# A change to a kernel

A Trainium2 kernel in raw Bass for eight cores. Each change is traced through the code before it is run; then its result is given, and at the end why.

## The inputs

The reference program's inputs, by name, type and shape, before any split over the cores:

~~~text
x: float32 [2, 256, 512]
ctx_2048: float32 [2, 4096, 512]
mask_1xSxS2_ff0: float32 [1, 256, 4096]
L0_xattn_Wq: float32 [512, 2048]
L0_xattn_bq: float32 [2048]
L0_xattn_Wk: float32 [512, 512]
L0_xattn_bk: float32 [512]
L0_xattn_Wv: float32 [512, 512]
L0_xattn_bv: float32 [512]
L0_xattn_Wo: float32 [2048, 512]
L0_xattn_qn_w: float32 [128]
L0_xattn_kn_w: float32 [128]
L0_attn_wq: float32 [512, 512]
L0_attn_wk: float32 [512, 512]
L0_attn_wv: float32 [512, 512]
L0_attn_wo: float32 [512, 512]
L0_attn_lambda_q1: float32 [16]
L0_attn_lambda_k1: float32 [16]
L0_attn_lambda_q2: float32 [16]
L0_attn_lambda_k2: float32 [16]
L0_attn_subln_w: float32 [32]
L0_ffn_w_gate_up: float32 [4096, 512]
L0_ffn_w_proj: float32 [512, 2048]
~~~

## The kernel

This version passes the check below. Parts that the changes do not touch are left out, as marked.

~~~python
from contextlib import ExitStack
import concourse.bass as bass
from concourse import mybir
F32 = mybir.dt.float32
F32R = mybir.dt.float32r
BF16 = mybir.dt.bfloat16
ALU = mybir.AluOpType
ACT = mybir.ActivationFunctionType
AX = mybir.AxisListType
P = 128
BANK = 512
B, S, D = 2, 256, 512
SE = 4096
NH, NKV, HD = 16, 4, 128
GROUP = NH // NKV
DC = D // P
QT = S // P
CORES = 8
SHARE = CORES // B
ROWS = S // SHARE
LN_EPS = 1e-5
PARTS = 4
ER = SE // PARTS
ET = ER // P
ECH = ER // BANK
UNITS = NKV * QT
USC = ECH * GROUP
SCORES = UNITS * USC
STEPS = UNITS * ET
LEAD = USC + GROUP + 2
HUGE = 3.0e38
DH, DE = 16, 32
DHEADS = D // DE
HC = P // DE
LAMBDA_INIT = 0.8 - 0.6 * 2.718281828459045 ** (-0.3 * 12)
H = 4 * D
QG = 64
NG = D // QG
GU_PIECES = 2 * H // P
PIECES = GU_PIECES + DC * (H // BANK)
FT = H // P
FFN_EPS = 2.0 ** -23
class Memory:
    def __init__(self, nc, ctx, tag):
        self.nc, self.ctx, self.tag = nc, ctx, tag
        self.sems = []
        ctx.callback(self.clear)
    def clear(self):
        if self.sems:
            self.nc.clear_and_free_semaphores(self.sems)
            self.nc.all_engine_barrier()
    def sb(self, name, shape, dt=F32):
        return self.ctx.enter_context(self.nc.sbuf_tensor(f"{self.tag}_{name}", shape, dt))
    def ps(self, name, shape=(P, BANK), dt=F32):
        return self.ctx.enter_context(self.nc.psum_tensor(f"{self.tag}_{name}", list(shape), dt))
    def sem(self, name):
        self.sems.append(self.nc.alloc_semaphore(f"{self.tag}_{name}"))
        return self.sems[-1]
def f32(ap):
    return ap.bitcast(F32)
# ... lines 61 to 63 left out
    def ternary(step):
        for what, lag in ternary_lag.items():
            i, early = divmod(step - lag, 4)
            if early == 0 and 0 <= i < PIECES:
                order.append((what, 0, i))
# ... lines 69 to 75 left out
    def add(part, text):
        for word in text.split():
            order.append((word[0], part, int(word[1:])))
    exponentials = (0, 1, 3, 4)
    for part in range(PARTS):
# ... lines 81 to 123 left out
def cross_attention_stage(nc, ident, ident16, neghalf, headeps, ones, p, mask_sb, o, tw, ins, q_dram, ternary_dram,
                          dw, dw_in, diff_inputs):
    d_kT, d_v, d_qm, fold, subs = diff_inputs
    x_dram, context, mask, Wq, bq, Wkv, bk, bv, Wo, ffn_w = (
        ins[n] for n in ("x", "context", "mask", "Wq", "bq", "Wkv", "bk", "bv", "Wo", "ffn_w"))
    order = cross_order()
    with ExitStack() as ctx:
        m = Memory(nc, ctx, "x")
        kT_hi = m.sb("kT_hi", [P, NKV, ER], F32R)
        kT_lo = m.sb("kT_lo", [P, NKV, ER], F32R)
        v_hi = m.sb("v_hi", [P, ET, BANK], F32R)
        v_lo = m.sb("v_lo", [P, ET, BANK], F32R)
# ... lines 136 to 142 left out
        bk_sb = m.sb("bk", [P, BANK])
        bv_sb = m.sb("bv", [P, NKV])
        nw = m.sb("nw", [P, 2])
        qscale = m.sb("qscale", [P, 2])
# ... lines 147 to 152 left out
        qrs = m.sb("qrs", [P, GROUP])
        c_in = m.sb("c_in", [P, 2, D])
        cT_hi = m.sb("cT_hi", [P, 3, DC, P], F32R)
        cT_lo = m.sb("cT_lo", [P, 3, DC, P], F32R)
        taken = [ROWS + 1]
        def take(*shape):
            n = shape[0] * (shape[1] if len(shape) > 1 else 1)
            taken[0] += n
            a = tw[:, taken[0] - n:taken[0]]
            return a if len(shape) == 1 else a.rearrange("p (a b) -> p a b", b=shape[1])
        lam, prod, dots, lexp, ldiff, factor, sub, half1, half, fold1, d_stats, d_mv, d_veps, d_rstd = (
            take(*shape) for shape in ((4, DH), (2, DH), (2,), (2,), (1,), (1,), (1,), (2 * HC,), (2 * HC,), (ROWS,),
                                       (QT, 6), (QT, 2), (QT,), (QT,)))
        d_xn = c_in
        d_xT = o[:, 2 * QT:3 * QT, :].rearrange("p t n -> p (t n)").rearrange("p (c n) -> p c n", c=DC)
        quarter = [p[:, i // 2, i % 2 * 2:i % 2 * 2 + 2].rearrange("p r e -> p (r e)")
                   .rearrange("p (c n) -> p c n", c=DC) for i in range(4)]
        w_raw = [quarter[0], quarter[2]]
        wq_raw = {1: quarter[1], 2: quarter[3], 3: quarter[0], 0: quarter[2]}
        xT_hi, xT_lo = ([a[:, t, :].rearrange("p (c n) -> p c n", c=DC) for t in range(QT)] for a in (pT_hi, pT_lo))
        wq_hi, wq_lo = ((a[:, DC:2 * DC, :], b[:, :, BANK:2 * BANK]) for a, b in ((v_hi, kT_hi), (v_lo, kT_lo)))
        bq_sb = mask_sb.rearrange("p t e -> p (t e)")
        x, xn, qb, qn = (o[:, 2 * i:2 * i + 2] for i in range(4))
        wo_raw = c_in
        oF_hi, oF_lo = cT_hi[:, 0].rearrange("p c n -> p (c n)"), cT_lo[:, 0].rearrange("p c n -> p (c n)")
        kb = m.sb("kb", [P, BANK])
        kn = m.sb("kn", [P, BANK])
        ssq = m.sb("ssq", [P, NKV])
        var = m.sb("var", [P, NKV])
        rs = m.sb("rs", [P, NKV])
        max_old = m.sb("max_old", [P, UNITS, GROUP])
        max_mid = m.sb("max_mid", [P, UNITS, GROUP])
        max_new = m.sb("max_new", [P, UNITS, GROUP])
        total = m.sb("total", [P, UNITS, GROUP])
        rtotal = m.sb("rtotal", [P, UNITS, GROUP])
        beta = m.sb("beta", [P, UNITS, GROUP])
        part_sum = m.sb("part_sum", [P, 2, GROUP])
        diff = m.sb("diff", [P, 2, GROUP])
        alpha = m.sb("alpha", [P, 2, GROUP])
        tw16 = m.sb("tw16", [P, 3, BANK], BF16)
        tsign = m.sb("tsign", [P, BANK], BF16)
        tabs = m.sb("tabs", [P, NG])
        tscale = m.sb("tscale", [P, 2, NG], BF16)
        tlimit = m.sb("tlimit", [P, NG])
        tbig = m.sb("tbig", [P, BANK], BF16)
        that = m.sb("that", [P, BANK], BF16)
        tr = m.sb("tr", [P, BANK], BF16)
        trT = m.sb("trT", [P, 2, BANK], BF16)
        ps_s = [m.ps(f"ps_s{i}") for i in range(2)]
        ps_pT = [m.ps(f"ps_pT{i}") for i in range(2)]
        ps_oT = m.ps("ps_oT")
        ps_k = m.ps("ps_k")
        ps_v = m.ps("ps_v")
        ps_turn = m.ps("ps_turn")
        d_ps_q = (ps_s[1], ps_oT)
        d_ps_k = (ps_pT[0], ps_s[1])
        d_ps_v = (ps_pT[1], ps_turn)
        ps_y = (ps_k, ps_v)
        w_in = [[m.sem(f"w_in{i}_{c}") for c in range(DC)] for i in range(2)]
        wo_in = m.sem("wo_in")
        bk_in = m.sem("bk_in")
        bv_in = m.sem("bv_in")
        cleared = m.sem("cleared")
        ready = m.sem("ready")
        x_in = [m.sem(f"x_in{t}") for t in range(QT)]
        wq_in = [m.sem(f"wq_in{g}") for g in range(NKV)]
        bq_in = m.sem("bq_in")
        nw_in = m.sem("nw_in")
        stats_done = m.sem("stats_done")
        mv_done = m.sem("mv_done")
        veps_done = m.sem("veps_done")
        rstd_done = m.sem("rstd_done")
        xn_done = m.sem("xn_done")
        xT_ps = m.sem("xT_ps")
        xT_hi_done = m.sem("xT_hi_done")
        xT_lo_done = m.sem("xT_lo_done")
        wq_hi_done = m.sem("wq_hi_done")
        wq_lo_done = m.sem("wq_lo_done")
        scale_done = m.sem("scale_done")
        q_ps = m.sem("q_ps")
        qb_done = m.sem("qb_done")
        qssq_done = m.sem("qssq_done")
        qvar_done = m.sem("qvar_done")
        qrs_done = m.sem("qrs_done")
        qn_done = m.sem("qn_done")
        qT_ps = m.sem("qT_ps")
        q_hi_done = m.sem("q_hi_done")
        q_lo_done = m.sem("q_lo_done")
        q_stored = [m.sem(f"q_stored{i}") for i in range(2)]
        x_again = m.sem("x_again")
        w_hi_done = m.sem("w_hi_done")
        w_lo_done = m.sem("w_lo_done")
        ctx_in = [m.sem(f"ctx_in{i}") for i in range(2)]
        mask_in = m.sem("mask_in")
        q_in = [m.sem(f"q_in{i}") for i in range(2)]
        cT_hi_done = m.sem("cT_hi_done")
        cT_lo_done = m.sem("cT_lo_done")
        k_ps = m.sem("k_ps")
        kb_done = m.sem("kb_done")
        ssq_done = m.sem("ssq_done")
        var_done = m.sem("var_done")
        rs_done = m.sem("rs_done")
        kn_done = m.sem("kn_done")
        kT_ps = m.sem("kT_ps")
        kT_hi_done = m.sem("kT_hi_done")
        kT_lo_done = m.sem("kT_lo_done")
        v_ps = m.sem("v_ps")
        v_hi_done = m.sem("v_hi_done")
        v_lo_done = m.sem("v_lo_done")
        s_ps = m.sem("s_ps")
        scored = m.sem("scored")
        exp_done = m.sem("exp_done")
        pT_ps = m.sem("pT_ps")
        pT_hi_done = m.sem("pT_hi_done")
        pT_lo_done = m.sem("pT_lo_done")
        pv_done = m.sem("pv_done")
        oT_done = m.sem("oT_done")
        oN_ps = m.sem("oN_ps")
# ... lines 271 to 317 left out
        def heads(a):
            return a.rearrange("p (h d) -> p h d", d=HD)
        def over_heads(a):
            return a.unsqueeze(2).to_broadcast([P, GROUP, HD])
        def grouped(a):
            return a.rearrange("p (g k) -> p g k", k=QG)
        def over_group(a):
            return a.unsqueeze(2).to_broadcast([P, NG, QG])
        @block.sync
        def _(sp):
            def load_context(tile):
                if tile < PARTS * ET:
                    if tile >= 2:
                        sp.wait_ge(cT_lo_done, tile - 1)
                    sp.dma_start(c_in[:, tile % 2, :], context[tile].rearrange("p c n -> p (c n)"))\
                      .then_inc(ctx_in[tile % 2], 16)
            def load_queries(n):
                if n < PARTS * UNITS:
                    sp.wait_ge(s_ps, (n - 1) * USC)
                    if n < 4:
                        sp.wait_ge(q_stored[n % 2], UNITS // 2 * 16)
                    sp.dma_start(f32(q[:, n % 2]), q_dram[n % UNITS].rearrange("a p n -> p a n"))\
                      .then_inc(q_in[n % 2], 16)
            def load_mask(part):
                if part >= 1:
                    sp.wait_ge(scored, part * SCORES)
                else:
                    sp.wait_ge(qb_done, UNITS)
                for t in range(QT):
                    sp.dma_start(mask_sb[:, t, :], mask[t * P:(t + 1) * P, part * ER:(part + 1) * ER])\
                      .then_inc(mask_in, 16)
            def load_ternary(k):
                if k < PIECES:
                    if k >= 1:
                        sp.wait_ge(tw16_done, k)
                    sp.dma_start(tw[:, :], ffn_w[k]).then_inc(tw_in, 16)
            def load_output_weights(pair):
                sp.wait_ge(cT_lo_done, PARTS * ET)
                sp.wait_ge(w_lo_done, 2 * DC + 2 * pair)
                sp.dma_start(wo_raw[:, :, :], Wo[pair]).then_inc(wo_in, 16)
            load_context(0)
            for c in range(DC):
                sp.dma_start(w_raw[0][:, c, :], Wkv[0, :, c, :]).then_inc(w_in[0][c], 16)
            sp.dma_start(bk_sb[:, :], bk.partition_broadcast(P)).then_inc(bk_in, 16)
            load_context(1)
            for c in range(DC):
                sp.dma_start(w_raw[1][:, c, :], Wkv[1, :, c, :]).then_inc(w_in[1][c], 16)
            load_context(2)
            for t in range(QT):
                sp.dma_start(x[:, t, :], x_dram[t]).then_inc(x_in[t], 16)
            def load_query_bias(g):
                cols = slice(g * BANK, (g + 1) * BANK)
                sp.dma_start(bq_sb[:, cols], bq[cols].partition_broadcast(P)).then_inc(bq_in, 16)
            sp.dma_start(wq_raw[1], Wq[1]).then_inc(wq_in[1], 16)
            load_query_bias(1)
            load_context(3)
            sp.dma_start(nw[:, 0:1], ins["qn_w"].rearrange("(p a) -> p a", a=1)).then_inc(nw_in, 16)
            sp.dma_start(nw[:, 1:2], ins["kn_w"].rearrange("(p a) -> p a", a=1)).then_inc(nw_in, 16)
            sp.dma_start(bv_sb[:, :], bv).then_inc(bv_in, 16)
            sp.dma_start(wq_raw[2], Wq[2]).then_inc(wq_in[2], 16)
            load_query_bias(2)
            sp.wait_ge(w_lo_done, DC)
            sp.dma_start(wq_raw[3], Wq[3]).then_inc(wq_in[3], 16)
            load_query_bias(3)
            sp.wait_ge(w_lo_done, 2 * DC)
            sp.dma_start(wq_raw[0], Wq[0]).then_inc(wq_in[0], 16)
            load_query_bias(0)
            load_ternary(0)
            for what, part, i in order:
                if what == "C":
                    if part * ET + i >= 2:
                        load_context(part * ET + i + 2)
                elif what == "Y":
                    sp.wait_ge(q_lo_done, i + 1)
                    sp.dma_start(q_dram[(i + QT) % UNITS].rearrange("a p n -> p a n"), f32(q[:, i % 2]))\
                      .then_inc(q_stored[i % 2], 16)
                elif what == "I":
                    load_mask(0)
                elif what == "S" and i % USC == USC - 1:
                    load_queries(part * UNITS + i // USC + 2)
                    if i == SCORES - 1 and part + 1 < PARTS:
                        load_mask(part + 1)
                    if i == SCORES - 1 and part == PARTS - 1:
                        sp.wait_ge(scored, PARTS * SCORES)
                        sp.dma_start(dw[0], ins["dweights"][0]).then_inc(dw_in[0], 16)
                        sp.wait_ge(tr_done, PIECES)
                        for k in range(4):
                            sp.dma_start(lam[:, k, :], ins["lambdas"][k].partition_broadcast(P))\
                              .then_inc(d_small_in, 16)
                        sp.dma_start(sub, ins["subln_w"]).then_inc(d_small_in, 16)
                elif what == "X" and part * ET + i == PARTS * ET - 1:
                    load_output_weights(0)
                elif what == "Qa":
                    load_ternary(i + 1)
                elif what == "Qf":
                    sp.wait_ge(trT_done, i + 1)
                    sp.dma_start(ternary_dram[i], trT[:, i % 2, :]).then_inc(t_stored[i % 2], 16)
                elif what == "P" and i % 2 == 1 and i + 1 < NH:
                    load_output_weights((i + 1) // 2)
                elif what == "O" and i == 2 * QT - 1:
                    sp.wait_ge(oF_ps, 2 * QT)
                    for t in range(QT):
                        sp.dma_start(o[:, QT + t, :], x_dram[t]).then_inc(x_again, 16)
                elif what == "T" and part == PARTS - 1 and i == STEPS - ET - 1:
# ... lines 422 to 427 left out
        def _(pe):
            turn_free = []
            v_free = []
            def wait_free(free, sem, count):
                for waited in free:
                    pe.wait_ge(*waited)
                free[:] = [(sem, count)]
            def keep_busy(n):
                for _ in range(n):
                    nc.tensor.matmul(ps_oT[:, 0:P], ident16[:, :], ident16[:, :], start=True, stop=True)
            def project(tile, ps, slot, done):
                pe.wait_ge(cT_lo_done, tile + 1)
                n = 0
                for c in range(DC):
                    if tile == 0:
                        if slot == 0 and c >= 1:
                            keep_busy(14)
                        pe.wait_ge(w_lo_done, slot * DC + c + 1)
                    for a, w in ((cT_hi, w_hi), (cT_hi, w_lo), (cT_lo, w_hi)):
                        last = nc.tensor.matmul(ps[:, :], a[:, tile % 3, c, :], w[slot][:, c, :],
                                                start=(n == 0), stop=(n == 3 * DC - 1))
                        n += 1
                last.then_inc(done, 1)
            for what, part, i in order:
# ... lines 452 to 492 left out
                elif what == "V":
                    wait_free(v_free, v_lo_done, part * ET + i + 1)
                    project(part * ET + i, ps_v, 1, v_ps)
                elif what == "X":
                    tile = part * ET + i
                    pe.wait_ge(kn_done, tile + 1)
                    wait_free(turn_free, kT_lo_done, tile + 1)
                    for g in range(NKV):
                        last = nc.tensor.transpose(ps_turn[:, g * P:(g + 1) * P], kn[:, g * HD:(g + 1) * HD],
                                                   ident[:, :])
# ... lines 503 to 566 left out
                elif what == "Z":
# ... lines 568 to 574 left out
                    for r in range(GROUP):
                        for k, (a, w) in enumerate(((oF_hi, w_hi), (oF_hi, w_lo), (oF_lo, w_hi))):
                            last = nc.tensor.matmul(ps_y[t][:, :], a[:, r * P:(r + 1) * P], w[g % 2][:, r, :],
                                                    start=(g == 0 and r == 0 and k == 0),
                                                    stop=(g == NKV - 1 and r == GROUP - 1 and k == 2))
                    last.then_inc(y_ps, 1)
                elif what == "b":
# ... lines 582 to 623 left out
        def _(act):
            def split(slot):
                for c in range(DC):
                    act.wait_ge(w_in[slot][c], 16)
                    nc.scalar.copy(w_hi[slot][:, c, :], w_raw[slot][:, c, :]).then_inc(w_hi_done, 1)
            for what, part, i in order:
# ... lines 630 to 635 left out
                elif what == "w":
                    act.wait_ge(wq_in[(i + 1) % NKV], 16)
                    if i >= 2:
                        act.wait_ge(q_ps, (i - 1) * QT)
                    for c in range(DC):
                        nc.scalar.copy(wq_hi[i % 2][:, c, :], wq_raw[(i + 1) % NKV][:, c, :]).then_inc(wq_hi_done, 1)
                elif what == "G":
                    act.wait_ge(qb_done, i + 1)
# ... lines 644 to 660 left out
                elif what == "C":
                    tile = part * ET + i
                    act.wait_ge(ctx_in[tile % 2], (tile // 2 + 1) * 16)
                    if tile >= 3:
                        act.wait_ge(v_ps, tile - 2)
                    nc.scalar.copy(cT_hi[:, tile % 3].rearrange("p c n -> p (c n)"), c_in[:, tile % 2, :])\
                      .then_inc(cT_hi_done, 1)
                elif what == "V":
                    tile = part * ET + i
                    act.wait_ge(v_ps, tile + 1)
                    if part >= 1:
                        act.wait_ge(pv_done, part * STEPS - ET + i + 1)
                    nc.scalar.copy(v_hi[:, i, :], ps_v[:, :]).then_inc(v_hi_done, 1)
                elif what == "X":
# ... lines 675 to 678 left out
                    nc.scalar.copy(kT_hi[:, :, i * P:(i + 1) * P],
                                   ps_turn[:, :].rearrange("p (g n) -> p g n", g=NKV)).then_inc(kT_hi_done, 1)
                elif what == "E":
                    u, r = i // GROUP, i % GROUP
# ... lines 683 to 725 left out
                elif what == "P":
# ... lines 727 to 729 left out
                    else:
                        act.wait_ge(v_ps, PARTS * ET)
                    act.wait_ge(wo_in, (i // 2 + 1) * 16)
                    nc.scalar.copy(w_hi[g % 2][:, r, :], wo_raw[:, i % 2, :]).then_inc(w_hi_done, 1)
# ... lines 734 to 742 left out
                    act.wait_ge(d_setup, 5)
                    nc.scalar.activation(lexp, dots, ACT.Exp).then_inc(lexp_done, 1)
                elif what == "h":
                    act.wait_ge(d_xT_ps, i + 1)
                    nc.scalar.copy(d_xT[:, :, i * P:(i + 1) * P], ps_s[0][:, :].rearrange("p (c n) -> p c n", c=DC))\
                      .then_inc(d_xT_done, 1)
                elif what == "k":
                    act.wait_ge(d_k_ps, i + 1)
                    nc.scalar.copy(d_kT[:, :, i * P:(i + 1) * P],
                                   d_ps_k[i][:, :].rearrange("p (a n) -> p a n", a=DC))
                elif what == "v":
                    act.wait_ge(d_v_ps, i + 1)
                    nc.scalar.copy(d_v[:, i, :], d_ps_v[i][:, :])
        @block.vector
        def _(dve):
            def split(slot):
                for c in range(DC):
                    dve.wait_ge(w_hi_done, slot * DC + c + 1)
                    nc.vector.tensor_tensor(w_lo[slot][:, c, :], w_raw[slot][:, c, :], f32(w_hi[slot][:, c, :]),
                                            ALU.subtract).then_inc(w_lo_done, 1)
            for what, part, i in order:
                if what == "M":
                    split(i)
                elif what == "L":
                    for t in range(QT):
                        dve.wait_ge(x_in[t], 16)
                        nc.vector.bn_stats(stats[:, t, :], x[:, t, :]).then_inc(stats_done, 1)
                    for t in range(QT):
                        dve.wait_ge(stats_done, t + 1)
                        nc.vector.bn_aggr(mv[:, t, :], stats[:, t, :]).then_inc(mv_done, 1)
                elif what == "N":
                    for t in range(QT):
                        dve.wait_ge(rstd_done, t + 1)
                        nc.vector.tensor_scalar(xn[:, t, :], x[:, t, :], mv[:, t, 0:1], rstd[:, t:t + 1],
                                                ALU.subtract, ALU.mult).then_inc(xn_done, 1)
                elif what == "D":
                    for t in range(QT):
                        dve.wait_ge(xT_hi_done, t + 1)
                        nc.vector.tensor_tensor(pT_lo[:, t, :], ps_pT[t][:, :], f32(pT_hi[:, t, :]), ALU.subtract)\
                          .then_inc(xT_lo_done, 1)
                elif what == "w":
                    if i >= 2:
                        dve.wait_ge(q_ps, (i - 1) * QT)
                    for c in range(DC):
                        dve.wait_ge(wq_hi_done, i * DC + c + 1)
                        nc.vector.tensor_tensor(wq_lo[i % 2][:, c, :], wq_raw[(i + 1) % NKV][:, c, :],
                                                f32(wq_hi[i % 2][:, c, :]), ALU.subtract).then_inc(wq_lo_done, 1)
                elif what == "G":
                    g, slot = (i + QT) % UNITS // QT, i % 2
                    dve.wait_ge(q_ps, i + 1)
                    if i % QT == 0:
                        dve.wait_ge(bq_in, (i // QT + 1) * 16)
                    if i >= 2:
                        dve.wait_ge(qn_done, i - 1)
                    nc.vector.tensor_tensor(qb[:, slot, :], ps_s[slot][:, :], bq_sb[:, g * BANK:(g + 1) * BANK],
                                            ALU.add).then_inc(qb_done, 1)
                elif what == "Y":
                    if i == 0:
                        dve.wait_ge(nw_in, 32)
                        nc.vector.tensor_tensor(qscale[:, 0:1], nw[:, 0:1], nw[:, 1:2], ALU.mult).then_inc(scale_done, 1)
                        dve.wait_ge(scale_done, 1)
                        nc.vector.tensor_scalar(qscale[:, 1:2], qscale[:, 0:1], float(HD) ** 0.5, None, ALU.mult)\
                          .then_inc(scale_done, 1)
                    dve.wait_ge(q_hi_done, i + 1)
                    nc.vector.scalar_tensor_tensor(q[:, i % 2, 1, :], ps_pT[i % 2][:, :], qscale[:, 1:2],
                                                   f32(q[:, i % 2, 0, :]), ALU.mult, ALU.subtract)\
                      .then_inc(q_lo_done, 1)
                elif what == "C":
                    tile = part * ET + i
                    dve.wait_ge(cT_hi_done, tile + 1)
                    nc.vector.tensor_tensor(cT_lo[:, tile % 3].rearrange("p c n -> p (c n)"), c_in[:, tile % 2, :],
                                            f32(cT_hi[:, tile % 3].rearrange("p c n -> p (c n)")), ALU.subtract)\
                      .then_inc(cT_lo_done, 1)
                elif what == "K":
                    tile = part * ET + i
                    dve.wait_ge(k_ps, tile + 1)
                    if tile >= 1:
                        dve.wait_ge(kn_done, tile)
                    else:
                        dve.wait_ge(bk_in, 16)
                    nc.vector.tensor_tensor(kb[:, :], ps_k[:, :], bk_sb[:, :], ALU.add).then_inc(kb_done, 1)
                    dve.wait_ge(kb_done, tile + 1)
                    if tile >= 1:
                        dve.wait_ge(var_done, tile)
                    for g in range(NKV):
                        head = kb[:, g * HD:(g + 1) * HD]
                        last = nc.vector.tensor_tensor_reduce(
                            out=ps_k[:, g * HD:(g + 1) * HD], in0=head, in1=head, scale=1.0, scalar=0.0, op0=ALU.mult,
                            op1=ALU.add, accum_out=ssq[:, g:g + 1])
                    last.then_inc(ssq_done, 1)
                elif what == "V":
                    tile = part * ET + i
                    dve.wait_ge(v_hi_done, tile + 1)
                    nc.vector.tensor_tensor(v_lo[:, i, :], ps_v[:, :], f32(v_hi[:, i, :]), ALU.subtract)\
                      .then_inc(v_lo_done, 1)
                elif what == "X":
                    tile = part * ET + i
                    dve.wait_ge(kT_hi_done, tile + 1)
                    nc.vector.tensor_tensor(kT_lo[:, :, i * P:(i + 1) * P],
                                            ps_turn[:, :].rearrange("p (g n) -> p g n", g=NKV),
                                            f32(kT_hi[:, :, i * P:(i + 1) * P]), ALU.subtract).then_inc(kT_lo_done, 1)
                elif what == "S":
                    n, u, c, r = part * SCORES + i, i // USC, i // GROUP % ECH, i % GROUP
                    unit = part * UNITS + u
                    dve.wait_ge(s_ps, n + 1)
                    if i == 0:
                        dve.wait_ge(mask_in, (part + 1) * QT * 16)
                        dve.wait_ge(init_done, 3)
                        dve.wait_ge(wq_lo_done, NKV * DC)
                        if part >= 1:
                            dve.wait_ge(max_kept, part * UNITS)
                    if unit >= 2 and r == 0:
                        dve.wait_ge(pT_ps, (unit - 2) * ET + (c + 1) * (ET // ECH))
                    if c >= 1:
                        dve.wait_ge(scored, n - GROUP + 1)
                    dve.sem_inc(dve_waited, 1)
                    before, after = (max_old, max_mid) if c == 0 else (max_mid, max_new)
                    nc.vector.tensor_tensor_reduce(
                        out=p[:, u % 2, r, c * BANK:(c + 1) * BANK], in0=ps_s[n % 2][:, :],
                        in1=mask_sb[:, u % QT, c * BANK:(c + 1) * BANK], scale=-1.0,
                        scalar=before[:, u, r:r + 1], op0=ALU.add, op1=ALU.min,
                        accum_out=after[:, u, r:r + 1]).then_inc(scored, 1)
                elif what == "A":
                    unit = part * UNITS + i
                    dve.wait_ge(scored, (unit + 1) * USC)
                    if unit >= 2:
                        dve.wait_ge(alpha_done, unit - 1)
                    nc.vector.tensor_tensor(diff[:, unit % 2, :], max_new[:, i, :], max_old[:, i, :], ALU.subtract)\
                      .then_inc(diff_done, 1)
                elif what == "H":
                    n = part * STEPS + i
                    dve.wait_ge(pT_hi_done, n + 1)
                    nc.vector.tensor_tensor(pT_lo[:, n % 2, :], ps_pT[n % 2][:, :], f32(pT_hi[:, n % 2, :]),
                                            ALU.subtract).then_inc(pT_lo_done, 1)
                elif what == "Qb":
                    slot = i % 2
# ... lines 879 to 899 left out
                elif what == "P":
                    slot, r = i // GROUP % 2, i % GROUP
                    dve.wait_ge(w_hi_done, 2 * DC + i + 1)
                    nc.vector.tensor_tensor(w_lo[slot][:, r, :], wo_raw[:, i % 2, :], f32(w_hi[slot][:, r, :]),
                                            ALU.subtract).then_inc(w_lo_done, 1)
                elif what == "U" and part == PARTS - 1:
                    dve.wait_ge(total_done, part * UNITS + i + 1)
# ... lines 907 to 917 left out
                elif what == "O":
# ... lines 919 to 921 left out
                    nc.vector.scalar_tensor_tensor(oF_lo[:, :], ps_turn[:, :], bv_sb[:, i // QT:i // QT + 1],
                                                   f32(oF_hi[:, :]), ALU.add, ALU.subtract).then_inc(oF_lo_done, 1)
                elif what == "c":
                    dve.wait_ge(scored, PARTS * SCORES)
# ... lines 926 to 936 left out
                    dve.wait_ge(lexp_done, 1)
                    nc.vector.tensor_tensor(ldiff, lexp[:, 1:2], lexp[:, 0:1], ALU.subtract).then_inc(d_setup, 1)
                    nc.vector.memset(factor[0:ROWS, :], 1.0).then_inc(d_setup, 1)
                    dve.wait_ge(d_setup, 7)
# ... lines 941 to 945 left out
                elif what == "n":
# ... lines 947 to 951 left out
                    dve.wait_ge(d_stats_done, i + 1)
                    nc.vector.bn_aggr(d_mv[:, i, :], d_stats[:, i, :]).then_inc(d_mv_done, 1)
                    dve.wait_ge(d_rstd_done, i + 1)
                    dve.wait_ge(w_lo_done, 2 * DC + NH)
                    nc.vector.tensor_scalar(d_xn[:, i, :], o[:, i, :], d_mv[:, i, 0:1], d_rstd[:, i:i + 1],
                                            ALU.subtract, ALU.mult).then_inc(d_xn_done, 1)
                elif what == "m":
                    dve.wait_ge(d_q_ps, i + 1)
                    dve.wait_ge(pT_ps, PARTS * STEPS)
                    for j in range(2):
                        nc.vector.tensor_tensor(d_qm[:, 2 * i + j], d_ps_q[i][:, j * ROWS:(j + 1) * ROWS].unsqueeze(1)
                                                .to_broadcast([P, 2 * HC, ROWS]),
                                                half.unsqueeze(2).to_broadcast([P, 2 * HC, ROWS]), ALU.mult)\
                          .then_inc(d_qm_done, 1)
        @block.gpsimd
        def _(pool):
            nc.gpsimd.memset(neghalf[:, :], -0.5).then_inc(ready, 1)
            nc.gpsimd.memset(headeps[:, :], HD * 1e-6).then_inc(ready, 1)
            nc.gpsimd.memset(ones[:, :], 1.0).then_inc(ready, 1)
            nc.gpsimd.memset(ident[:, :], 0.0).then_inc(cleared, 1)
            nc.gpsimd.memset(ident16[:, :], 0.0).then_inc(cleared, 1)
            pool.wait_ge(cleared, 2)
            for a in (ident, ident16):
                nc.gpsimd.affine_select(out=a[:, :], in_=a[:, :], compare_op=ALU.not_equal, fill=1.0, base=0,
                                        pattern=[[-1, P]], channel_multiplier=1).then_inc(ready, 1)
            nc.gpsimd.memset(total[:, :, :], 0.0).then_inc(init_done, 1)
            nc.gpsimd.memset(max_old[:, :, :], HUGE).then_inc(init_done, 1)
            pool.wait_ge(ready, 5)
            pool.wait_ge(init_done, 2)
            for what, part, i in order:
                if what == "L":
                    for t in range(QT):
                        pool.wait_ge(mv_done, t + 1)
                        nc.gpsimd.tensor_scalar(veps[:, t:t + 1], mv[:, t, 1:2], LN_EPS, None, ALU.add)\
                          .then_inc(veps_done, 1)
                        pool.wait_ge(veps_done, t + 1)
                        nc.gpsimd.tensor_tensor(rstd[:, t:t + 1], veps[:, t:t + 1], neghalf[:, 0:1], ALU.pow)\
                          .then_inc(rstd_done, 1)
                elif what == "G":
                    slot = i % 2
                    pool.wait_ge(qssq_done, i + 1)
                    nc.gpsimd.tensor_tensor(qvar[:, :], qssq[:, :], headeps[:, 0:GROUP], ALU.add).then_inc(qvar_done, 1)
                    pool.wait_ge(qvar_done, i + 1)
                    nc.gpsimd.tensor_tensor(qrs[:, :], qvar[:, :], neghalf[:, 0:GROUP], ALU.pow).then_inc(qrs_done, 1)
                    pool.wait_ge(qrs_done, i + 1)
                    nc.gpsimd.tensor_tensor(heads(qn[:, slot, :]), heads(qb[:, slot, :]), over_heads(qrs[:, :]),
                                            ALU.mult).then_inc(qn_done, 1)
                elif what == "I":
                    pool.wait_ge(qT_ps, UNITS)
                    nc.gpsimd.memset(o[:, :, :], 0.0).then_inc(init_done, 1)
                    pool.wait_ge(init_done, 3)
                elif what == "K":
                    tile = part * ET + i
                    pool.wait_ge(ssq_done, tile + 1)
                    nc.gpsimd.tensor_tensor(var[:, :], ssq[:, :], headeps[:, 0:NKV], ALU.add).then_inc(var_done, 1)
                    pool.wait_ge(var_done, tile + 1)
                    nc.gpsimd.tensor_tensor(rs[:, :], var[:, :], neghalf[:, 0:NKV], ALU.pow).then_inc(rs_done, 1)
                    pool.wait_ge(rs_done, tile + 1)
                    if tile >= 1:
                        pool.wait_ge(kT_ps, tile)
                    nc.gpsimd.tensor_tensor(heads(kn[:, :]), heads(kb[:, :]), over_heads(rs[:, :]), ALU.mult)\
                      .then_inc(kn_done, 1)
                elif what == "B":
                    unit = part * UNITS + i
                    pool.wait_ge(alpha_done, unit + 1)
                    nc.gpsimd.tensor_tensor(total[:, i, :], total[:, i, :], alpha[:, unit % 2, :], ALU.mult)\
                      .then_inc(total_scaled, 1)
                    pool.wait_ge(total_scaled, unit + 1)
                    pool.wait_ge(exp_done, (unit + 1) * GROUP)
                    nc.gpsimd.tensor_tensor(total[:, i, :], total[:, i, :], part_sum[:, i % 2, :], ALU.add)\
                      .then_inc(total_done, 1)
                elif what == "U" and part == PARTS - 1:
                    unit = part * UNITS + i
                    pool.wait_ge(alpha_done, unit + 1)
                    pool.wait_ge(rtotal_done, i + 1)
                    nc.gpsimd.tensor_tensor(beta[:, i, :], alpha[:, unit % 2, :], rtotal[:, i, :], ALU.mult)\
                      .then_inc(beta_done, 1)
                    pool.wait_ge(beta_done, i + 1)
                    nc.gpsimd.tensor_tensor(heads(o[:, i, :]), heads(o[:, i, :]), over_heads(beta[:, i, :]), ALU.mult)\
                      .then_inc(o_scaled, 1)
                elif what == "J" and part < PARTS - 1:
                    unit = part * UNITS + i
                    pool.wait_ge(alpha_done, unit + 1)
                    nc.gpsimd.tensor_tensor(heads(o[:, i, :]), heads(o[:, i, :]), over_heads(alpha[:, unit % 2, :]),
                                            ALU.mult).then_inc(o_scaled, 1)
                    pool.wait_ge(o_scaled, unit + 1)
                    pool.wait_ge(oN_done, unit + 1)
                    nc.gpsimd.tensor_tensor(o[:, i, :], o[:, i, :], oN[:, :], ALU.add).then_inc(joined, 1)
                elif what == "Qa":
                    pool.wait_ge(tw_in, (i + 1) * 16)
                    if i >= 3:
                        pool.wait_ge(tr_done, i - 2)
                    nc.gpsimd.tensor_copy(tw16[:, i % 3, :], tw[:, :]).then_inc(tw16_done, 1)
                elif what == "n":
                    pool.wait_ge(d_mv_done, i + 1)
                    nc.gpsimd.tensor_scalar(d_veps[:, i:i + 1], d_mv[:, i, 1:2], LN_EPS, None, ALU.add)\
                      .then_inc(d_veps_done, 1)
                    pool.wait_ge(d_veps_done, i + 1)
                    nc.gpsimd.tensor_tensor(d_rstd[:, i:i + 1], d_veps[:, i:i + 1], neghalf[:, 0:1], ALU.pow)\
                      .then_inc(d_rstd_done, 1)
                elif what == "Qd":
                    slot = i % 2
                    pool.wait_ge(tbig_done, i + 1)
# ... lines 1055 to 1061 left out
                    pool.wait_ge(that_done, i + 1)
                    nc.gpsimd.tensor_tensor(that[:, :], that[:, :], tw16[:, i % 3, :], ALU.subtract)\
                      .then_inc(tdelta_done, 1)
def tail_stage(nc, ident, ident16, neghalf, ones, x1, spare, diff_inputs, dw_o_dram, dw_o_in, ternary_dram, out, stored):
    kT, v, qm, fold, subs = diff_inputs
    with ExitStack() as ctx:
# ... lines 1068 to 1091 left out
        NB = 4
        HB = FT * ROWS // NB
# ... lines 1094 to 1145 left out
        PAIRS = DHEADS // 2
# ... lines 1147 to 1157 left out
        UT = HB // ROWS
        @block.sync
        def _(sp):
            sp.dma_start(dw_o[:, :, :], dw_o_dram).then_inc(dw_o_in, 16)
            for i in range(4):
                n = GU_PIECES // 4
                sp.dma_start(gu[:, i * n:(i + 1) * n].rearrange("p k c n -> p k (c n)"),
                             ternary_dram[i * n:(i + 1) * n].rearrange("k p n -> p k n")).then_inc(gu_in, 16)
            sp.dma_start(pr[:, :].rearrange("p k c n -> p k (c n)"),
                         ternary_dram[GU_PIECES:PIECES].rearrange("k p n -> p k n")).then_inc(pr_in, 16)
            sp.wait_ge(res_done, 1)
            sp.dma_start(out, res[:, :]).then_inc(stored, 16)
            sp.wait_ge(stored, 16)
        @block.vector
        def _(dve):
            def negated_max(n):
                dve.wait_ge(s_ps, n + 1)
                nc.vector.tensor_reduce(nmax[:, 2 * n:2 * n + 2], ps_s[n % 3][:, :].rearrange("p (h s) -> p h s", h=2),
                                        AX.X, ALU.max, negate=True).then_inc(nmax_done, 1)
            def turning(n):
                dve.wait_ge(exp_done, n + 1)
                nc.vector.reciprocal(rsum[:, 2 * n:2 * n + 2], sums[:, 2 * n:2 * n + 2]).then_inc(rsum_done, 1)
                dve.wait_ge(rsum_done, n + 1)
                nc.vector.tensor_tensor(turn[:, 2 * n:2 * n + 2, :], fold[:, :].unsqueeze(1)
                                        .to_broadcast([P, 2, ROWS]), rsum[:, 2 * n:2 * n + 2].unsqueeze(2)
                                        .to_broadcast([P, 2, ROWS]), ALU.mult).then_inc(turn_done, 1)
            def per_head(a):
                return a.rearrange("p (h e) -> p h e", e=DE)
            def head_norm(i):
                half_heads = slice(i * DHEADS // 2, (i + 1) * DHEADS // 2)
                cols = slice(i * D // 2, (i + 1) * D // 2)
                dve.wait_ge(sq_done, i + 1)
                nc.vector.reduce_sum(ssq[:, half_heads], per_head(sq[:, cols]), axis=AX.X).then_inc(ssq_done, 1)
                dve.wait_ge(ssq_done, i + 1)
                nc.vector.tensor_scalar(var[:, half_heads], ssq[:, half_heads], 1.0 / DE, 1e-5, ALU.mult, ALU.add)\
                  .then_inc(var_done, 1)
# ... lines 1194 to 1201 left out
            for i in range(2):
                half_heads = slice(i * DHEADS // 2, (i + 1) * DHEADS // 2)
                cols = slice(i * D // 2, (i + 1) * D // 2)
                dve.wait_ge(rs_done, i + 1)
                nc.vector.tensor_tensor(per_head(y[:, cols]), per_head(ps_o[i][0:ROWS, 0:D // 2]),
                                        rs[:, half_heads].unsqueeze(2).to_broadcast([ROWS, DHEADS // 2, DE]),
                                        ALU.mult).then_inc(y_done, 1)
            for i in range(2):
                cols = slice(i * D // 2, (i + 1) * D // 2)
                dve.wait_ge(z_ps, i + 1)
                nc.vector.tensor_tensor(x2[:, cols], ps_z[i][0:ROWS, 0:D // 2], x1[0:ROWS, 0, cols], ALU.add)\
                  .then_inc(x2_done, 1)
                dve.wait_ge(x2_done, i + 1)
                nc.vector.bn_stats(x2_stats[:, i, :], x2[:, cols]).then_inc(x2_stats_done, 1)
            dve.wait_ge(x2_stats_done, 2)
            nc.vector.bn_aggr(mv[:, :], x2_stats[:, :, :].rearrange("p i s -> p (i s)")).then_inc(mv_done, 1)
            dve.wait_ge(rstd_done, 1)
            nc.vector.tensor_scalar(xn[:, :], x2[:, :], mv[:, 0:1], rstd[:, 0:1], ALU.subtract, ALU.mult)\
              .then_inc(xn_done, 1)
            turned = ps_zT[:, 0:DC * ROWS].rearrange("p (c n) -> p c n", c=DC)
            dve.wait_ge(zb_done[0], 1)
            nc.vector.tensor_tensor(zr[:, :, :], turned, zb[0][:, :, :], ALU.subtract).then_inc(zr_done, 1)
            dve.wait_ge(zb_done[1], 1)
            nc.vector.tensor_tensor(zb[2][:, :, :], zr[:, :, :], zb[1][:, :, :], ALU.subtract).then_inc(zb_done[2], 1)
            def sigmoid(n):
                dve.wait_ge(en_done, n + 1)
                nc.vector.tensor_scalar(en1[:, n, :], en[:, n, :], 1.0, None, ALU.add).then_inc(en1_done, 1)
                dve.wait_ge(en1_done, n + 1)
                nc.vector.reciprocal(sig[:, n, :], en1[:, n, :]).then_inc(sig_done, 1)
                dve.wait_ge(sig_done, n + 1)
                nc.vector.tensor_tensor(gs[:, n, :], ps_g[n], sig[:, n, :], ALU.mult).then_inc(gs_done, 1)
            def hidden(n):
                dve.wait_ge(gs_done, n + 1)
                dve.wait_ge(u_ps, n + 1)
                nc.vector.tensor_tensor(h[:, n, :], ps_u[n], gs[:, n, :], ALU.mult).then_inc(h_done, 1)
# ... lines 1237 to 1250 left out
        def _(pool):
# ... lines 1252 to 1260 left out
            for n in range(NB):
                pool.wait_ge(hb_done[0], n + 1)
                nc.gpsimd.tensor_tensor(hr[:, n, :], h[:, n, :], hb[0][:, n, :], ALU.subtract).then_inc(hr_done, 1)
                pool.wait_ge(hb_done[1], n + 1)
                nc.gpsimd.tensor_tensor(hb[2][:, n, :], hr[:, n, :], hb[1][:, n, :], ALU.subtract)\
                  .then_inc(hb_done[2], 1)
            pool.wait_ge(fvar_done, 1)
# ... lines 1268 to 1270 left out
            def exponentials(n):
                act.wait_ge(nmax_done, n + 1)
                for j in range(2):
                    i = 2 * n + j
                    last = nc.scalar.activation(e[:, i, :], ps_s[n % 3][:, j * S:(j + 1) * S], ACT.Exp,
                                                bias=nmax[:, i:i + 1], accum_out=sums[:, i:i + 1])
                last.then_inc(exp_done, 1)
            def unload(n):
                act.wait_ge(cT_ps, n + 1)
                nc.scalar.copy(cT[:, 2 * n:2 * n + 2].rearrange("p h t n -> p (h t n)"),
                               ps_c[n % 2][:, 0:2 * QT * ROWS]).then_inc(cT_done, 1)
            def squares(i):
                act.wait_ge(o_ps, i + 1)
                nc.scalar.activation(sq[:, i * D // 2:(i + 1) * D // 2], ps_o[i][0:ROWS, 0:D // 2], ACT.Square)\
                  .then_inc(sq_done, 1)
# ... lines 1286 to 1301 left out
            def gate(n):
                act.wait_ge(g_ps, n + 1)
                nc.scalar.activation(en[:, n, :], ps_g[n], ACT.Exp, scale=-1.0).then_inc(en_done, 1)
            def parts(n):
                act.wait_ge(h_done, n + 1)
                nc.scalar.copy(hb[0][:, n, :], h[:, n, :]).then_inc(hb_done[0], 1)
                nc.scalar.activation(hsq[:, n, :], h[:, n, :], ACT.Square).then_inc(hsq_done, 1)
                act.wait_ge(hr_done, n + 1)
                nc.scalar.copy(hb[1][:, n, :], hr[:, n, :]).then_inc(hb_done[1], 1)
# ... lines 1311 to 1316 left out
            def score(n):
                a = n * 2 // HC
                if n >= 3:
                    pe.wait_ge(exp_done, n - 2)
                for j in range(2):
                    i = (2 * n + j) % HC
                    last = nc.tensor.matmul(ps_s[n % 3][:, j * S:(j + 1) * S],
                                            qm[:, a, 2 * i:2 * i + 2, :].rearrange("p j n -> p (j n)"), kT[:, a, :],
                                            start=True, stop=True)
                last.then_inc(s_ps, 1)
            def transpose(n):
                pe.wait_ge(turn_done, n + 1)
                if n >= 2:
                    pe.wait_ge(cT_done, n - 1)
                for j in range(2):
                    for t in range(QT):
                        k = (j * QT + t) * ROWS
                        last = nc.tensor.matmul(ps_c[n % 2][:, k:k + ROWS], e[:, 2 * n + j, t * P:(t + 1) * P],
                                                turn[:, 2 * n + j, :], start=True, stop=True)
                last.then_inc(cT_ps, 1)
            def weigh(n):
                pe.wait_ge(cT_done, n + 1)
                for j in range(2):
                    i = 2 * n + j
                    for t in range(QT):
                        k = i % (DHEADS // 2) * DE
                        last = nc.tensor.matmul(ps_o[2 * i // DHEADS][0:ROWS, k:k + DE], cT[:, i, t, :],
                                                v[:, t, i * DE:(i + 1) * DE], start=(t == 0), stop=(t == QT - 1))
                if n % (PAIRS // 2) == PAIRS // 2 - 1:
                    last.then_inc(o_ps, 1)
# ... lines 1347 to 1355 left out
            def keep_busy(n):
                for _ in range(n):
                    nc.tensor.matmul(ps_idle[:, 0:P], ident16[:, :], ident16[:, :], start=True, stop=True)
# ... lines 1359 to 1399 left out
            def squares_sum(n):
                pe.wait_ge(hsq_done, n + 1)
                for i in range(UT):
                    last = nc.tensor.matmul(ps_sum[0:ROWS, 0:2], hsq[:, n, i * ROWS:(i + 1) * ROWS], ones[:, 0:2],
                                            start=(n == 0 and i == 0), stop=(n == NB - 1 and i == UT - 1))
                return last
            def down(n):
                pe.wait_ge(hb_done[2], n + 1)
                for i in range(UT):
                    t = n * UT + i
                    k, c = t // DC, t % DC
                    for part in hb:
                        last = nc.tensor.matmul(ps_f[0:ROWS, :], part[:, n, i * ROWS:(i + 1) * ROWS],
                                                pr[:, k * DC:(k + 1) * DC, c, :],
                                                start=(t == 0 and part is hb[0]), stop=(t == FT - 1 and part is hb[2]))
                return last
# ... lines 1416 to 1424 left out
def perceiver_layer(nc, ins, out):
    with ExitStack() as ctx:
# ... lines 1427 to 1445 left out
        q_dram = nc.dram_tensor("q_dram", (UNITS, 2, P, BANK), F32, kind="Internal").ap()
        ternary_dram = nc.dram_tensor("ternary_dram", (PIECES, P, BANK), BF16, kind="Internal").ap()
# ... lines 1448 to 1451 left out
def build_program(nc, shapes):
    ins = {name: nc.dram_tensor(f"in_{name}", shape, F32, kind="ExternalInput").ap() for name, shape in shapes.items()}
    out = nc.dram_tensor("out", (ROWS, D), F32, kind="ExternalOutput").ap()
    perceiver_layer(nc, ins, out)
def kernel(x, ctx_2048, mask_1xSxS2_ff0, L0_xattn_Wq, L0_xattn_bq, L0_xattn_Wk, L0_xattn_bk, L0_xattn_Wv,
# ... lines 1457 to 1462 left out
    def chunked(w):
        return np.asarray(w).reshape(DC, P, -1).transpose(1, 0, 2)
    x, mask = np.asarray(x), np.asarray(mask_1xSxS2_ff0)[0]
    proj = np.asarray(L0_ffn_w_proj).reshape(DC, P, DC, BANK).transpose(2, 0, 1, 3)
    shared = {
        "Wq": np.asarray(L0_xattn_Wq).reshape(DC, P, NKV, BANK).transpose(2, 1, 0, 3),
        "bq": np.asarray(L0_xattn_bq),
        "qn_w": np.asarray(L0_xattn_qn_w),
        "kn_w": np.asarray(L0_xattn_kn_w),
        "Wkv": np.stack([chunked(L0_xattn_Wk), chunked(L0_xattn_Wv)]),
        "bk": np.asarray(L0_xattn_bk),
        "bv": np.asarray(L0_xattn_bv).reshape(NKV, P).T,
        "Wo": np.asarray(L0_xattn_Wo).reshape(NH // 2, 2, P, D).transpose(0, 2, 1, 3),
        "dweights": np.stack([chunked(np.asarray(w).T) for w in (L0_attn_wq, L0_attn_wk, L0_attn_wv, L0_attn_wo)]),
        "lambdas": np.stack([np.asarray(l) for l in (L0_attn_lambda_q1, L0_attn_lambda_k1, L0_attn_lambda_q2,
                                                      L0_attn_lambda_k2)]),
        "subln_w": np.tile(np.asarray(L0_attn_subln_w), P // DE).reshape(P, 1),
# ... lines 1480 to 1497 left out
~~~

## The check

Each version is built for the chip and then run in the instruction-level simulator with its race detector on. The run must end, and the outputs must be finite and agree with the reference within bounds. A version can fail by a data race, a semaphore race, a deadlock, NaN or inf, wrong values, a read of memory that it has not written, or a refusal by the build. The simulator fills memory that was never written with NaN and refuses most reads of bytes that still belong to an earlier tile.

## Change 1, to the kernel above

~~~diff
--- before.py
+++ after.py
@@ -216,7 +216,7 @@
         ready = m.sem("ready")
         x_in = [m.sem(f"x_in{t}") for t in range(QT)]
         wq_in = [m.sem(f"wq_in{g}") for g in range(NKV)]
-        bq_in = m.sem("bq_in")
+        bq_in = [m.sem(f"bq_in{g}") for g in range(NKV)]
         nw_in = m.sem("nw_in")
         stats_done = m.sem("stats_done")
         mv_done = m.sem("mv_done")
@@ -367,7 +367,7 @@
                 sp.dma_start(x[:, t, :], x_dram[t]).then_inc(x_in[t], 16)
             def load_query_bias(g):
                 cols = slice(g * BANK, (g + 1) * BANK)
-                sp.dma_start(bq_sb[:, cols], bq[cols].partition_broadcast(P)).then_inc(bq_in, 16)
+                sp.dma_start(bq_sb[:, cols], bq[cols].partition_broadcast(P)).then_inc(bq_in[g], 16)
             sp.dma_start(wq_raw[1], Wq[1]).then_inc(wq_in[1], 16)
             load_query_bias(1)
             load_context(3)
@@ -791,7 +791,7 @@
                     g, slot = (i + QT) % UNITS // QT, i % 2
                     dve.wait_ge(q_ps, i + 1)
                     if i % QT == 0:
-                        dve.wait_ge(bq_in, (i // QT + 1) * 16)
+                        dve.wait_ge(bq_in[g], 16)
                     if i >= 2:
                         dve.wait_ge(qn_done, i - 1)
                     nc.vector.tensor_tensor(qb[:, slot, :], ps_s[slot][:, :], bq_sb[:, g * BANK:(g + 1) * BANK],
@@ -807,12 +807,6 @@
                     nc.vector.scalar_tensor_tensor(q[:, i % 2, 1, :], ps_pT[i % 2][:, :], qscale[:, 1:2],
                                                    f32(q[:, i % 2, 0, :]), ALU.mult, ALU.subtract)\
                       .then_inc(q_lo_done, 1)
-                elif what == "C":
-                    tile = part * ET + i
-                    dve.wait_ge(cT_hi_done, tile + 1)
-                    nc.vector.tensor_tensor(cT_lo[:, tile % 3].rearrange("p c n -> p (c n)"), c_in[:, tile % 2, :],
-                                            f32(cT_hi[:, tile % 3].rearrange("p c n -> p (c n)")), ALU.subtract)\
-                      .then_inc(cT_lo_done, 1)
                 elif what == "K":
                     tile = part * ET + i
                     dve.wait_ge(k_ps, tile + 1)
@@ -1000,6 +994,14 @@
                     pool.wait_ge(qT_ps, UNITS)
                     nc.gpsimd.memset(o[:, :, :], 0.0).then_inc(init_done, 1)
                     pool.wait_ge(init_done, 3)
+                elif what == "C":
+                    tile = part * ET + i
+                    pool.wait_ge(cT_hi_done, tile + 1)
+                    if tile >= 3:
+                        pool.wait_ge(v_ps, tile - 2)
+                    nc.gpsimd.tensor_tensor(cT_lo[:, tile % 3].rearrange("p c n -> p (c n)"), c_in[:, tile % 2, :],
+                                            f32(cT_hi[:, tile % 3].rearrange("p c n -> p (c n)")), ALU.subtract)\
+                      .then_inc(cT_lo_done, 1)
                 elif what == "K":
                     tile = part * ET + i
                     pool.wait_ge(ssq_done, tile + 1)
~~~

### Trace

1. Hunks, in order.
 - `bq_in` becomes a list of NKV = 4 semaphores.
 - `load_query_bias(g)` increments `bq_in[g]` by 16.
 - DVE "G" waits `bq_in[g]` >= 16 instead of `(i // QT + 1) * 16`.
 - DVE loses "C", which wrote `cT_lo[:, tile % 3]` from `c_in[:, tile % 2]` and `cT_hi`, and its wait on `cT_hi_done`.
 - Pool gains "C" with the same operands, the `cT_hi_done` wait, an added `v_ps` wait, and the `cT_lo_done` increment.

2. Bias group index. UNITS = 8 and QT = 2, so `g = (i + QT) % UNITS // QT` gives 1 at i=0, 2 at i=2, 3 at i=4 and 0 at i=6. Odd i keeps the same g and follows its even partner on DVE. The loads go out as 1, 2, 3, 0, one each. Each semaphore has one DMA adding 16 and one wait for 16, so the wait means that exact slice has landed. The Trainium skill (DMA page) says two DMAs in flight on one semaphore can fill each other's count; separate semaphores rule that out here.

3. Is the list cleaned up? `m.sem` appends each handle to `self.sems`, so `clear` receives plain handles. Three more semaphores are allocated; the total cannot be formed because declarations are left out. The only printed users of `bq_in` are the load and DVE "G", both altered.

4. Operand legality on Pool. `c_in`, `cT_hi` and `cT_lo` all come from `m.sb`, so no PSUM is touched. All are 4-byte and each side is [128, 512] after the rearrange. The output is F32R; the Trainium skill does not say that GpSimd may not write it, and `tensor_tensor` with `subtract` already runs on Pool with `that` and `tw16`. Each Q7 core works on its own 16 partitions, and the writer of `cT_hi` is ACT, awaited by `cT_hi_done`.

5. Does Pool overwrite `cT_lo` too early? Tiles 0, 1, 2 use slots 0, 1, 2 with no predecessor. Tile 3 reuses slot 0 and waits `v_ps` >= 1, tile 0's V projection. Tile 31 reuses slot 1 and waits `v_ps` >= 29, tile 28's. If tile 28's K projection is issued before its V, in-order matmul completion covers it. The order is in `cross_order`, left out; ACT relies on the same `act.wait_ge(v_ps, tile - 2)` for `cT_hi`, and `cT_hi_done` carries that to Pool, as it carried it to DVE. Closed to the same strength as the order that carries `cT_hi`.

6. Is `c_in` reloaded too early? `load_context(tile)` waits `cT_lo_done` >= tile - 1: tile 2 waits for 1, tile 31 for 30. Pool increments after its read, and that followed ACT's read through `cT_hi_done`. `wo_raw` waits `cT_lo_done` >= PARTS * ET = 32. Later `d_xn` writes wait `w_lo_done` >= 2 * DC + NH, behind the Wo loads. All close.

7. `oF_lo` aliases `cT_lo[:, 0]` and is written by DVE, formerly the same engine. Slot 0's last tile is 30; PE `project` waits `cT_lo_done`, and the "O" work reads PE output in `ps_turn`. The exact DVE waits at "O" are partly left out, but its `ps_turn` operand is produced by PE after those projections.

8. Could Pool deadlock at the start? SP issues x after `load_context(2)`, which needs `cT_lo_done` >= 1. If "L" preceded "C" tile 0, Pool would block on `mv_done`. DVE "L" itself waits `x_in`, so in the version that passes DVE "C" 0 must precede "L"; the shared order places Pool's likewise. `load_context(3)` needs `cT_lo_done` >= 2, and `Wq[2]` and bias 2 follow it. DVE "G" at i=2 needs that bias, so "C" 1 precedes it in the same list, and Pool's "G" at i=2 as well.

9. Later cycles? Pool "C" waits on ACT's same entry and an earlier "V". Pool-only entries "I", "B", "J" and "Qa" wait on queries, exponentials, joins and loads. `load_ternary(i + 1)` is issued at "Qa" i, before Pool's next "Qa". No printed wait points from one of these to a later context tile; their positions in `cross_order` are left out.

10. What did the removed DVE waits and increments carry besides `cT_lo`? PE used to learn DVE progress through `cT_lo_done`. For `ps_v`, `wait_free(v_free, v_lo_done, ...)` is explicit; for `ps_turn`, `kT_lo_done` is. The waits before `ps_k` is rewritten lie in the left-out "K" branch; Pool "K" itself waits `ssq_done`, so a Pool `cT_lo_done` behind it still carries that. On DVE, `v_lo` and `kT_lo` follow `v_hi_done` and `kT_hi_done`, `qb` follows `qn_done`, and `p` follows `pT_ps`. None needs the lost `cT_hi_done` wait.

11. No printed line fails. The riskiest new access is Pool's `cT_lo` write over slot tile % 3, closed by `pool.wait_ge(v_ps, tile - 2)`; the residual doubt is PE's unseen "K" wait and the position of Pool entries in the order. The forecast is a pass.

Verdict before the run: it passes the check (chance of passing: 83 in 100).

### Result

The version passed the check. It also gave the right result on a Trainium2 chip.

## Why change 1 passed

A near version failed with a semaphore race:

~~~text
SemaphoreRace: DVE (I-8433) waits for semaphore $124 x_bq_in >= 16, which can be met by SP (I-68) (incremented it to 16) and also by SP (I-81) (incremented it to 64): on hardware the wait may pass after either.
~~~

From that version to this one:

~~~diff
--- before.py
+++ after.py
@@ -217,5 +217,5 @@
         x_in = [m.sem(f"x_in{t}") for t in range(QT)]
         wq_in = [m.sem(f"wq_in{g}") for g in range(NKV)]
-        bq_in = m.sem("bq_in")
+        bq_in = [m.sem(f"bq_in{g}") for g in range(NKV)]
         nw_in = m.sem("nw_in")
         stats_done = m.sem("stats_done")
@@ -368,5 +368,5 @@
             def load_query_bias(g):
                 cols = slice(g * BANK, (g + 1) * BANK)
-                sp.dma_start(bq_sb[:, cols], bq[cols].partition_broadcast(P)).then_inc(bq_in, 16)
+                sp.dma_start(bq_sb[:, cols], bq[cols].partition_broadcast(P)).then_inc(bq_in[g], 16)
             sp.dma_start(wq_raw[1], Wq[1]).then_inc(wq_in[1], 16)
             load_query_bias(1)
@@ -792,5 +792,5 @@
                     dve.wait_ge(q_ps, i + 1)
                     if i % QT == 0:
-                        dve.wait_ge(bq_in, (i // QT + 1) * 16)
+                        dve.wait_ge(bq_in[g], 16)
                     if i >= 2:
                         dve.wait_ge(qn_done, i - 1)
~~~

The easiest place to break was DVE's first bias wait. The near version keeps `bq_in` as one semaphore, fed by four `load_query_bias` DMAs in the order 1, 2, 3, 0. The message says the wait for 16 can be met by I-68 (to 16) and by I-81 (to 64). Counting SP instructions from bias 1, I-68 is likely that load and I-81 the bias 0 load.

Here `.then_inc(bq_in[g], 16)` and `dve.wait_ge(bq_in[g], 16)` give each wait one possible producer. The rule comes from the message (a wait that different increments can meet) and from the DMA page: where a wait counts only some of the DMAs in flight together on one semaphore, partial completions can fill one another's count.

The old wait also stands in the passing kernel. There DVE itself raised `cT_lo_done`, which `load_context(3)` awaits before biases 2, 3 and 0 are issued; change 1 gives that increment to Pool. That link alone does not explain why the old wait passed there. If `G` 0 stood before `C` 1 in the order, Pool's `C` 1 would follow Pool's `G` 0, which reads the `qb` that DVE writes behind its bias wait, so biases 2, 3 and 0 would still be held back. Biases 3 and 0 also still wait for `w_lo_done`, which DVE raises. What protected the old wait cannot be read here: `cross_order` is left out, and the message names no ordering.

The moved subtraction stays ordered by `pool.wait_ge(cT_hi_done, tile + 1)` and `pool.wait_ge(v_ps, tile - 2)`.

The trace in hindsight. The forecast was right. Step 2 decided it: one DMA and one wait value per `bq_in[g]`, which is what the near version lacks.

Step 9 is false in "Pool-only entries": `I` and `Qa` also have SP branches, `load_mask(0)` and `load_ternary(i + 1)`, `B` also has an ACT branch, and `J` has PE, ACT and DVE branches.

Step 10 listed what `cT_lo_done` carried to PE but not that it also tied SP's bias loads to DVE. Step 11 ranked the `cT_lo` slot as riskiest; the near run failed at `bq_in`.

Steps 5, 7, 8, 9 and 10 leaned on left-out lines. The pass settles, for this build, the doubts about PE's "K" wait, the placing of Pool's entries and the F32R output on Pool; the chip result was right too.

To carry over. When work that increments a semaphore moves to another engine, check which DMA issues that semaphore held back. Where several of those DMAs share one counter with partial waits, check that each wait can still be met only by the increments it counts.
